# Edge one-hot compares moved from Vector to GpSimd, and the edge-type lookup packed into one 24-row matmul per chunk

A Trainium2 kernel in raw Bass, reviewed for correctness before it was run.

## The reference

~~~python
import numpy as np
import jax
import jax.numpy as jnp
def _softmax(x, axis=-1):
    return jax.nn.softmax(x, axis=axis)
def _gelu(x):
    return jax.nn.gelu(x, approximate=True)
def _silu(x):
    return jax.nn.silu(x)
def _sigmoid(x):
    return jax.nn.sigmoid(x)
def _layernorm(x, axis=-1, eps=1e-05):
    m = jnp.mean(x, axis=axis, keepdims=True)
    v = jnp.var(x, axis=axis, keepdims=True)
    return (x - m) / jnp.sqrt(v + eps)
def _scatter_add(tgt, idx, src, axis=0):
    return tgt.at[idx].add(src)
def _segment_sum(src, seg, n):
    return jax.ops.segment_sum(src, seg, n)
kernel_name = 'mk_gnn_ffn_d1_gnn_r8_a18304'
def setup_inputs(seed: int=0):
    np.random.seed(seed)
    _w = jnp.asarray
    def _rec_inputs():
        import jax
        import jax.numpy as jnp
        _gk = jax.random.key(seed)
        x = -0.0002117 + 1 * jax.random.normal(jax.random.fold_in(_gk, 1), (1250, 512), jnp.float32)
        src = jax.random.randint(jax.random.fold_in(_gk, 2), (20000,), 0, 1250, jnp.int32)
        dst = jax.random.randint(jax.random.fold_in(_gk, 3), (20000,), 0, 1250, jnp.int32)
        _o = jnp.argsort(dst, stable=True)
        src = src[_o]
        dst = dst[_o]
        edge_type_8 = jax.random.randint(jax.random.fold_in(_gk, 12), (20000,), 0, 8, jnp.int32)
        edge_weight = jax.random.uniform(jax.random.fold_in(_gk, 13), (20000,), jnp.float32, 0.0, 0.999999)
        return (x, src, dst, edge_type_8, edge_weight)
    x, src, dst, edge_type_8, edge_weight = _rec_inputs()
    def _L0_gnn_setup():
        import jax, jax.numpy as jnp
        import numpy as np
        N, IN_DIM, H, D, E = (6250, 512, 8, 64, 100000)
        NEG_SLOPE = 0.2
        LN_EPS = 1e-05
        key = jax.random.key(seed)
        ks = jax.random.split(key, 8)
        x = jax.random.normal(ks[0], (N, IN_DIM), dtype=jnp.float32)
        edge_index = jax.random.randint(ks[1], (2, E), 0, N, dtype=jnp.int64)
        edge_type = jax.random.randint(ks[2], (E,), 0, 8, dtype=jnp.int64)
        edge_weight = jax.random.uniform(ks[3], (E,), dtype=jnp.float32)
        W = jax.random.normal(ks[4], (H * D, IN_DIM), dtype=jnp.float32) * (1.0 / np.sqrt(IN_DIM))
        a_src = jax.random.normal(ks[5], (H, D), dtype=jnp.float32) * (1.0 / np.sqrt(D))
        a_dst = jax.random.normal(ks[6], (H, D), dtype=jnp.float32) * (1.0 / np.sqrt(D))
        et_emb = jax.random.normal(ks[7], (8, H), dtype=jnp.float32)
        ln_gamma = jnp.ones((H * D,), dtype=jnp.float32)
        ln_beta = jnp.zeros((H * D,), dtype=jnp.float32)
        return {'x': x, 'edge_index': edge_index, 'edge_type': edge_type, 'edge_weight': edge_weight, 'W': W, 'a_src': a_src, 'a_dst': a_dst, 'et_emb': et_emb, 'ln_gamma': ln_gamma, 'ln_beta': ln_beta}
    _L0_gnn_all = _L0_gnn_setup()
    _L0_gnn_in = {k: v for k, v in _L0_gnn_all.items() if k in ('W', 'a_src', 'a_dst', 'et_emb', 'ln_gamma', 'ln_beta')}
    del _L0_gnn_all
    def _L0_ffn_setup():
        import jax, jax.numpy as jnp
        import numpy as np
        B, S, D = (1, 512, 512)
        E, K, H = (64, 2, 256)
        HS = 256
        EPS = 1e-05
        key = jax.random.key(seed)
        ks = jax.random.split(key, 16)
        n = lambda k, shp, s=0.02: jax.random.normal(k, shp, dtype=jnp.float32) * s
        return {'x': jax.random.normal(ks[0], (B, S, D), dtype=jnp.float32), 'Wg': n(ks[1], (E, D)), 'bg': n(ks[2], (E,)), 'gamma': 1.0 + n(ks[3], (E, D)), 'beta': n(ks[4], (E, D)), 'W1': n(ks[5], (E, D, H)), 'b1': n(ks[6], (E, H)), 'W3': n(ks[7], (E, D, H)), 'b3': n(ks[8], (E, H)), 'W2': n(ks[9], (E, H, D)), 'b2': n(ks[10], (E, D)), 'gs': 1.0 + n(ks[11], (D,)), 'bs': n(ks[11], (D,)), 'Ws1': n(ks[12], (D, HS)), 'bs1': n(ks[12], (HS,)), 'Ws3': n(ks[13], (D, HS)), 'bs3': n(ks[13], (HS,)), 'Ws2': n(ks[14], (HS, D)), 'bs2': n(ks[15], (D,))}
    _L0_ffn_all = _L0_ffn_setup()
    _L0_ffn_in = {k: v for k, v in _L0_ffn_all.items() if k in ('Wg', 'bg', 'gamma', 'beta', 'W1', 'b1', 'W3', 'b3', 'W2', 'b2', 'gs', 'bs', 'Ws1', 'bs1', 'Ws3', 'bs3', 'Ws2', 'bs2')}
    del _L0_ffn_all
    return {'x': x, 'src': src, 'dst': dst, 'edge_type_8': edge_type_8, 'edge_weight': edge_weight, 'L0_gnn_W': _L0_gnn_in['W'], 'L0_gnn_a_src': _L0_gnn_in['a_src'], 'L0_gnn_a_dst': _L0_gnn_in['a_dst'], 'L0_gnn_et_emb': _L0_gnn_in['et_emb'], 'L0_gnn_ln_gamma': _L0_gnn_in['ln_gamma'], 'L0_gnn_ln_beta': _L0_gnn_in['ln_beta'], 'L0_ffn_Wg': _L0_ffn_in['Wg'], 'L0_ffn_bg': _L0_ffn_in['bg'], 'L0_ffn_gamma': _L0_ffn_in['gamma'], 'L0_ffn_beta': _L0_ffn_in['beta'], 'L0_ffn_W1': _L0_ffn_in['W1'], 'L0_ffn_b1': _L0_ffn_in['b1'], 'L0_ffn_W3': _L0_ffn_in['W3'], 'L0_ffn_b3': _L0_ffn_in['b3'], 'L0_ffn_W2': _L0_ffn_in['W2'], 'L0_ffn_b2': _L0_ffn_in['b2'], 'L0_ffn_gs': _L0_ffn_in['gs'], 'L0_ffn_bs': _L0_ffn_in['bs'], 'L0_ffn_Ws1': _L0_ffn_in['Ws1'], 'L0_ffn_bs1': _L0_ffn_in['bs1'], 'L0_ffn_Ws3': _L0_ffn_in['Ws3'], 'L0_ffn_bs3': _L0_ffn_in['bs3'], 'L0_ffn_Ws2': _L0_ffn_in['Ws2'], 'L0_ffn_bs2': _L0_ffn_in['bs2']}
def reference(x, src, dst, edge_type_8, edge_weight, L0_gnn_W, L0_gnn_a_src, L0_gnn_a_dst, L0_gnn_et_emb, L0_gnn_ln_gamma, L0_gnn_ln_beta, L0_ffn_Wg, L0_ffn_bg, L0_ffn_gamma, L0_ffn_beta, L0_ffn_W1, L0_ffn_b1, L0_ffn_W3, L0_ffn_b3, L0_ffn_W2, L0_ffn_b2, L0_ffn_gs, L0_ffn_bs, L0_ffn_Ws1, L0_ffn_bs1, L0_ffn_Ws3, L0_ffn_bs3, L0_ffn_Ws2, L0_ffn_bs2):
    import jax
    import jax.numpy as jnp
    def _L0_gnn_ref(x, edge_index, edge_type, edge_weight, W, a_src, a_dst, et_emb, ln_gamma, ln_beta):
        import jax, jax.numpy as jnp
        import numpy as np
        N, IN_DIM, H, D, E = (6250, 512, 8, 64, 100000)
        NEG_SLOPE = 0.2
        LN_EPS = 1e-05
        n, h_, d_ = (x.shape[0], a_src.shape[0], a_src.shape[1])
        h = (x @ W.T).reshape(n, h_, d_)
        src, dst = (edge_index[0], edge_index[1])
        h_src = h[src]
        e_src = jnp.einsum('ehd,hd->eh', h_src, a_src)
        e_dst = jnp.einsum('ehd,hd->eh', h[dst], a_dst)
        e = jax.nn.leaky_relu(e_src + e_dst, NEG_SLOPE)
        e = e * (1.0 + et_emb[edge_type])
        e = e * edge_weight[:, None]
        e_max = jnp.zeros((n, h_), x.dtype).at[dst].max(e)
        e = jnp.exp(e - e_max[dst])
        e_sum = jnp.zeros((n, h_), x.dtype).at[dst].add(e)
        alpha = e / (e_sum[dst] + 1e-10)
        msg = h_src * alpha[:, :, None]
        out = jnp.zeros((n, h_, d_), x.dtype).at[dst].add(msg).reshape(n, h_ * d_)
        out = out + x
        mu = jnp.mean(out, axis=-1, keepdims=True)
        var = jnp.var(out, axis=-1, keepdims=True)
        return (out - mu) / jnp.sqrt(var + LN_EPS) * ln_gamma + ln_beta
    def _L0_ffn_ref(x, Wg, bg, gamma, beta, W1, b1, W3, b3, W2, b2, gs, bs, Ws1, bs1, Ws3, bs3, Ws2, bs2):
        import jax, jax.numpy as jnp
        import numpy as np
        B, S, D = (1, 512, 512)
        E, K, H = (64, 2, 256)
        HS = 256
        EPS = 1e-05
        shape = x.shape
        xt = x.reshape(-1, D)
        T = xt.shape[0]
        scores = jax.nn.sigmoid(xt @ Wg.T + bg)
        w, idx = jax.lax.top_k(scores, K)
        w = w / w.sum(-1, keepdims=True)
        cw = jnp.zeros((T, E), xt.dtype).at[jnp.arange(T)[:, None], idx].add(w)
        mu = xt.mean(-1, keepdims=True)
        var = ((xt - mu) ** 2).mean(-1, keepdims=True)
        nx = (xt - mu) * jax.lax.rsqrt(var + EPS)
        W1p = gamma[:, :, None] * W1
        b1p = b1 + jnp.einsum('ed,edh->eh', beta, W1)
        W3p = gamma[:, :, None] * W3
        b3p = b3 + jnp.einsum('ed,edh->eh', beta, W3)
        h1 = jnp.einsum('td,edh->eth', nx, W1p) + b1p[:, None, :]
        h3 = jnp.einsum('td,edh->eth', nx, W3p) + b3p[:, None, :]
        h = jax.nn.silu(h1) * h3
        hw = h * cw.T[:, :, None]
        y = jnp.einsum('eth,ehd->td', hw, W2) + cw @ b2
        nxs = nx * gs + bs
        hs = jax.nn.silu(nxs @ Ws1 + bs1) * (nxs @ Ws3 + bs3)
        z = hs @ Ws2 + bs2
        return (y + z).reshape(shape)
    edge_index = jnp.stack([src, dst])
    x = x + _L0_gnn_ref(_layernorm(x, axis=-1), edge_index, edge_type_8, edge_weight, L0_gnn_W, L0_gnn_a_src, L0_gnn_a_dst, L0_gnn_et_emb, L0_gnn_ln_gamma, L0_gnn_ln_beta)
    x = x + _L0_ffn_ref(_layernorm(x, axis=-1)[None], L0_ffn_Wg, L0_ffn_bg, L0_ffn_gamma, L0_ffn_beta, L0_ffn_W1, L0_ffn_b1, L0_ffn_W3, L0_ffn_b3, L0_ffn_W2, L0_ffn_b2, L0_ffn_gs, L0_ffn_bs, L0_ffn_Ws1, L0_ffn_bs1, L0_ffn_Ws3, L0_ffn_bs3, L0_ffn_Ws2, L0_ffn_bs2)[0]
    return x
_drawn_inputs = setup_inputs
def setup_inputs(seed=0):
    import zlib
    import numpy as np
    out = dict(_drawn_inputs(seed))
    spreads = {'L0_gnn_ln_gamma': (1.0, 0.2), 'L0_gnn_ln_beta': (0.0, 0.1)}
    factors = {'L0_ffn_Wg': 4.011,
     'L0_ffn_bg': 8.0,
     'L0_ffn_gamma': 8.0,
     'L0_ffn_beta': 8.0,
     'L0_ffn_W1': 4.63,
     'L0_ffn_b1': 52.723,
     'L0_ffn_W3': 4.533,
     'L0_ffn_b3': 52.431,
     'L0_ffn_W2': 4.537,
     'L0_ffn_b2': 63.704,
     'L0_ffn_gs': 35.102,
     'L0_ffn_bs': 35.935,
     'L0_ffn_Ws1': 3.263,
     'L0_ffn_bs1': 64.0,
     'L0_ffn_Ws3': 3.195,
     'L0_ffn_bs3': 64.0,
     'L0_ffn_Ws2': 3.208,
     'L0_ffn_bs2': 45.072}
    for name, (base, spread) in spreads.items():
        noise = np.random.default_rng([zlib.crc32(name.encode()), seed]).standard_normal(out[name].shape)
        drawn = base * np.exp(spread * noise) if base else spread * noise
        out[name] = jnp.asarray(drawn.astype(out[name].dtype))
    for name, factor in factors.items():
        out[name] = (out[name] * factor).astype(out[name].dtype)
    return out
~~~

## The kernel before

This version passed the check below.

Parts that the change does not touch are left out, as marked.

~~~python
from contextlib import ExitStack
import concourse.bass as bass
from concourse import mybir
F32 = mybir.dt.float32
BF16 = mybir.dt.bfloat16
I32 = mybir.dt.int32
U32 = mybir.dt.uint32
ALU = mybir.AluOpType
ACT = mybir.ActivationFunctionType
AX_X = mybir.AxisListType.X
P = 128
EPS = 1e-5
TOKENS = 80
def gnn_moe_kernel(nc, x, src, dst, etype, eweight, W, a_src, a_dst, et_emb, ln_gamma, ln_beta,
                   Wg, bg, gamma, beta, W1, b1, W3, b3, W2, b2, gs, bs, Ws1, bs1, Ws3, bs3, Ws2, bs2, out):
    N, D = x.shape
    NE = src.shape[0]
    H, HD = a_src.shape
    TY = et_emb.shape[0]
    NT = -(-N // P)
    NPAD = NT * P
    LAST = N - (NT - 1) * P
    A = D // P
    GE = 2 * P
    NG = -(-NE // GE)
    NC = 2 * NG
    NX = NT - 1
    NI = NG + NX
    NCX = 2 * NI
    EPAD = NC * P
    PADNODE = NPAD - 1
    IB = 8
    SLOTS = 2 * IB
    ITER = NI // IB
    assert NI % IB == 0
    RW = GE + 2
    FULLC = NE // P
    REST = NE - FULLC * P
    NEX, _, HF = W1.shape
    M = HF // P
    TS = TOKENS
    NOV = (2 * N) // TS
    NTILE = NEX + NOV
    LNG = [(0, 3), (3, 6), (6, 8), (8, NT)]
    ROUND = 1.5 * 2 ** 23
    HV = H - 3
    NSH = -(-NPAD // 512)
    U = 4
    NIT = NEX // U
    SKIP = 1 << 20
    assert NT + 2 < NIT - 1
    BESIDE = {0: (("down", 1), ("down", 2)), 1: (("up", 4),), 2: (("up", 5),), 3: (("down", 3), ("down", 4)),
              4: (("cw", 0), ("cw", 1)), 5: (("cw", 2), ("down", 5)), 6: (("down", 6), ("down", 7)),
              7: (("down", 8), ("down", 9))}
    SPARE = (1, 7)
    def beside(e, kind):
        return sum(1 for g in range(e) for k, _ in BESIDE.get(g, ()) if k == kind)
    nx_d = nc.dram_tensor("nx_rows", [NPAD, D], F32).ap()
    y_d = nc.dram_tensor("y_rows", [2 * NPAD, D], F32).ap()
    h_d = nc.dram_tensor("h_rows", [NPAD, D], F32).ap()
    bkey_d = nc.dram_tensor("edge_keys", [3, EPAD], BF16).ap()
    with ExitStack() as ctx:
        ctx.enter_context(nc.allow_non_contiguous_dma(reason="a few hundred single elements of small inputs"))
        def sb(name, shape, dt=F32):
            return ctx.enter_context(nc.sbuf_tensor(name, shape, dt))
        def sem(name):
            return ctx.enter_context(nc.semaphore(name))
        arena = sb("arena", [P, 17500])
        class Carver:
            def __init__(self, buf, size):
                self.buf, self.size, self.at = buf, size, 0
            def __call__(self, shape, dt=F32):
                n = 1
                for d in shape[1:]:
                    n *= d
                words = (n * (2 if dt == BF16 else 4) + 3) // 4
                a = self.buf[0:shape[0], self.at:self.at + words]
                self.at += words
                assert self.at <= self.size, (self.at, self.size)
                if dt != F32:
                    a = a.bitcast(dt)[:, 0:n]
                if len(shape) > 2:
                    names = " ".join(f"d{k}" for k in range(1, len(shape)))
                    a = a.rearrange(f"p ({names}) -> p {names}", **{f"d{k}": shape[k] for k in range(1, len(shape))})
                return a
        first = Carver(arena, 17500)
        ps = ctx.enter_context(nc.psum_tensor("ps", [P, 8, 512], F32))
# ... lines 88 to 90 left out
        spare = sb("spare", [P, 16])
        iota_p = sb("iota_p", [P, 1])
        x_sb = sb("x_sb", [P, NT, D])
        xn = sb("xn", [P, NT, D])
        xT = sb("xT", [P, A, NPAD])
        acc = sb("acc", [P, NT, D])
        accs = sb("accs", [P, NT, H])
        stats = sb("stats", [P, NT, 6])
        mv = sb("mv", [P, NT, 2])
        rstd = sb("rstd", [P, NT])
        ring = sb("ring", [P, SLOTS, D])
        W_sb = first([P, A, D])
        WT = first([P, A, D])
        attn = first([P, 2, A])
        ablk = first([P, A * 2 * H])
        V = first([P, A, 2 * H])
        tab = first([P, 2, NT * H])
        tabr = first([P, 2 * NT * H])
        tab3 = first([P, 3, 2, NT * H], BF16)
        emb = first([TY, H])
        embr = first([TY, H])
        emb3 = first([TY, 3, H], BF16)
        erow = first([P, 2, 4, P], I32)
        erowf = first([P, 2, 4, P])
        ecol = sb("ecol", [P, 4, NC])
        hi = first([P, 2, NC], I32)
        hif = first([P, 2, NC])
        sel_hi = first([P, 2, NC, NT])
        srcx = sb("srcx", [P, NCX], U32)
        dloc = sb("dloc", [P, NCX])
        e_c = sb("e_c", [P, NC, H])
        p_c = sb("p_c", [P, NCX, H])
        PIECE = 10
        keys = first([P, 2, 3, PIECE * P], BF16)
        prod = first([P, 5 * 2 * NT * H])
        S = sb("S", [P, 4, P])
        idx_stage = sb("idx_stage", [P, 2, IB], U32)
# ... lines 128 to 230 left out
        PIECES = [(q * PIECE, min(PIECE, NC - q * PIECE)) for q in range(-(-NC // PIECE))]
        GROUPS = []
        for q, (c0, n) in enumerate(PIECES):
            for c in range(c0, c0 + n, 5):
                GROUPS.append((q, c, min(5, c0 + n - c)))
        KP = NE // 160
        @block.sync
        def _(sp):
            sp.wait_ge(s("erow_pad"), 1)
            for k, a in enumerate((src, dst, etype, eweight.bitcast(I32))):
                sp.dma_start(erow[:, 0, k, :], a[0:P * P].rearrange("(c e) -> c e", e=P)).then_inc(s("erow_in"), 16)
                sp.dma_start(erow[0:FULLC - P, 1, k, :],
                             a[P * P:FULLC * P].rearrange("(c e) -> c e", e=P)).then_inc(s("erow_in"), 16)
                sp.dma_start(erow[FULLC - P:FULLC - P + 1, 1, k, 0:REST],
                             a[FULLC * P:NE].rearrange("(a e) -> a e", a=1)).then_inc(s("erow_in"), 16)
            for k, a in enumerate((src, dst, etype)):
                sp.dma_start(kint[0:KP, k, :], a.rearrange("(p j) -> p j", j=160)).then_inc(s("key_in"), 16)
            sp.wait_ge(s("x_pad"), 1)
            for t in range(0, NT - 1, 3):
                sp.dma_start(x_sb[:, t:t + 3, :], x_main[:, t:t + 3, :]).then_inc(s("x_in"), 16)
            sp.dma_start(x_sb[0:LAST, NT - 1, :], x[(NT - 1) * P:N, :]).then_inc(s("x_in"), 16)
            sp.wait_ge(s("key_ready"), 3)
            for k in range(3):
                sp.dma_start(ek[k, 0:NE].rearrange("(p j) -> p j", j=160), kb[0:KP, k, :]).then_inc(s("key_out"), 16)
            sp.dma_start(ek[:, NE:EPAD], kpad[:, :]).then_inc(s("key_out"), 16)
            sp.wait_ge(s("key_out"), 64)
            for q, (c0, n) in enumerate(PIECES):
                if q >= 2:
                    sp.wait_ge(s("pe_sel"), sum(1 for g in GROUPS if g[0] <= q - 2))
                for k in range(3):
                    rows = P if k < 2 else TY
                    sp.dma_start(keys[0:rows, q % 2, k, 0:n * P],
                                 bass.AP(tensor=ek.tensor, offset=k * EPAD + c0 * P, ap=[[0, rows], [1, n * P]])
                                 ).then_inc(s(f"keys_landed{q % 2}"), 16)
            for t in range(NT):
                sp.wait_ge(s("act_h"), t + 1)
                sp.dma_start(h_d[t * P:(t + 1) * P, :], ring[:, t, :]).then_inc(s("h_out"), 16)
            sp.wait_ge(s("e_done"), 1)
            sp.wait_ge(s("dx_read"), 1)
            for o, i in ((gam[:, :], gamma[:, :]), (bet[:, :], beta[:, :]), (bb1[:, 0, :], b1[:, :]),
                         (bb1[:, 1, :], b3[:, :]), (wg[:, :], Wg[:, :]), (b2a[0:NEX, :], b2[:, :]),
                         (b2a[NEX:NEX + 1, :], bs2.rearrange("(a d) -> a d", a=1)),
                         (bg_b[:, :], bass.AP(tensor=bg.tensor, offset=0, ap=[[0, P], [1, NEX]])),
                         (lnp[:, 0, :], bass.AP(tensor=ln_gamma.tensor, offset=0, ap=[[0, P], [1, D]])),
                         (lnp[:, 1, :], bass.AP(tensor=ln_beta.tensor, offset=0, ap=[[0, P], [1, D]])),
                         (sg[:, 0, :], gs.rearrange("(p a) -> p a", a=A)), (sg[:, 1, :], bs.rearrange("(p a) -> p a", a=A)),
# ... lines 277 to 291 left out
            sp.wait_ge(s("pe_item"), NI)
            for k, w in enumerate((Ws1, Ws3)):
                sp.dma_start(ws13[:, k, :, :].rearrange("p a h -> p (a h)"),
                             w.rearrange("(p a) h -> p (a h)", a=A)).then_inc(s("sh_in"), 16)
# ... lines 296 to 319 left out
            for t in range(NT):
                if t >= 4:
                    sp.wait_ge(s("out_ready"), t - 3)
                rows = P if t < NT - 1 else LAST
                sp.dma_start(yin[0:rows, t % 4, :, :].rearrange("p k d -> p (k d)"), yv[t, 0:rows, :]).then_inc(s(f"y_in{t % 4}"), 16)
        @block.gpsimd
        def _(pool):
# ... lines 327 to 333 left out
            pool.memset(ones[:, :], 1.0)
            pool.iota(iota_p[:, :], pattern=[[0, 1]], base=0, channel_multiplier=1,
                      allow_small_or_imprecise_dtypes=True)
            pool.iota(iota_row[:, :], pattern=[[1, P]], base=0, channel_multiplier=0,
                      allow_small_or_imprecise_dtypes=True).then_inc(s("const"), 1)
            pool.memset(tri[:, :], 1.0)
            pool.memset(real[:, :], 1.0).then_inc(s("tri_done"), 1)
            pool.memset(far[:, :], 0.0).then_inc(s("tri_done"), 1)
            pool.wait_ge(s("tri_done"), 2)
            pool.affine_select(out=tri[:, :], in_=tri[:, :], compare_op=ALU.is_gt, fill=0.0, base=0,
                               pattern=[[1, P]], channel_multiplier=-1).then_inc(s("tri_done"), 1)
            pool.affine_select(out=real[:, :], in_=real[:, :], compare_op=ALU.is_gt, fill=0.0, base=LAST,
                               pattern=[[0, 1]], channel_multiplier=-1).then_inc(s("tri_done"), 1)
            pool.affine_select(out=far[:, :], in_=far[:, :], compare_op=ALU.is_gt, fill=1.0e6, base=LAST,
                               pattern=[[0, 1]], channel_multiplier=-1).then_inc(s("tri_done"), 1)
            pool.iota(payload[:, :, :], pattern=[[2 * P, NT], [1, 2]], base=1, channel_multiplier=2,
                      allow_small_or_imprecise_dtypes=True).then_inc(s("tri_done"), 1)
            pool.wait_ge(s("srcx_done"), 1)
            pool.wait_ge(s("h_out"), 16 * NT)
            def settle(k):
                pool.tensor_tensor(spare[:, k:k + 1], iota_p[:, :], iota_p[:, :], ALU.add)
            def body(i, first):
                for half in range(2):
                    if not first:
                        for k in range(half * IB, (half + 1) * IB):
                            pool.wait_ge(landed[k], 16 * i)
                        pool.wait_ge(s("pe_item"), IB * (i - 1) + half * IB // 2 + 2)
                        settle(12 + half)
                    pool.tensor_copy(idx_stage[:, half, :], srcx[:, bass.ds(SLOTS * i + IB * half, IB)]
                                     ).then_inc(s("stage"), 1)
                    pool.wait_ge(s("stage"), 2 * i + half + 1)
                    settle(14 + half)
                    for k in range(IB):
                        slot = half * IB + k
                        if not first and k == 4:
                            pool.wait_ge(s("pe_item"), IB * (i - 1) + slot // 2 + 2)
                            settle(slot // 4)
                        pool.indirect_dma_start(
                            out=ring[:, slot, :], out_offset=None, in_=h_d[:, :],
                            in_offset=bass.IndirectOffsetOnAxis(ap=idx_stage[:, half, k:k + 1], axis=0)
                        ).then_inc(landed[slot], 16)
            body(0, True)
            pool.wait_ge(s("pe_m"), 1)
            pool.memset(acc[:, :, :], 0.0).then_inc(s("acc_zero"), 1)
# ... lines 378 to 393 left out
            divide(1)
            for g in range(len(LNG)):
                times_gamma(g)
                if g + 2 < len(LNG):
                    divide(g + 2)
            pool.wait_ge(s("slots_done"), 1)
# ... lines 400 to 412 left out
            def experts(i, first, last):
# ... lines 414 to 416 left out
                if not last:
                    for u in range(U):
                        pool.wait_ge(xg_landed[u], 16 * i + 16)
                    pool.tensor_tensor(spare[:, 0:1], iota_p[:, :], iota_p[:, :], ALU.add)
                    pool.tensor_copy(stage_g[:, :], slot_tab[:, bass.ds(U * i + U, U), 0])
                elif not first:
                    pool.tensor_tensor(spare[:, 0:1], iota_p[:, :], iota_p[:, :], ALU.add)
                pool.tensor_copy(stage_s[:, :], slot_tab[:, bass.ds(U * i, U), 1]).then_inc(s("stage_s"), 1)
                pool.wait_ge(s("stage_s"), i + 1)
                settle(1)
                for u in range(U):
# ... lines 428 to 433 left out
                    scatter(u, u, y_out[u])
            experts(0, True, False)
            with pool.Fori(1, NIT - 1) as i:
                experts(i, False, False)
            experts(NIT - 1, False, True)
            for u in range(U):
                pool.wait_ge(y_out[u], 16 * NIT)
            n = pool.value_load(nover_i[0:1, 0:1], min_val=0, max_val=NOV)
            with pool.If(n > 0):
                with pool.Fori(0, n) as j:
# ... lines 444 to 446 left out
                    pool.tensor_copy(stage_s[:, 0:1], slot_tab[:, bass.ds(NEX + j, 1), 1]).then_inc(s("ov_stage"), 1)
                    pool.wait_ge(s("ov_stage"), j + 1)
                    settle(11)
                    gather(0, s("ov_g"))
                    pool.wait_ge(s("ov_step"), 7 * j + 7)
                    settle(12)
                    scatter(0, 0, s("ov_s"))
                    pool.wait_ge(s("ov_s"), 16 * j + 16)
                    pool.tensor_tensor(spare[:, 13:14], iota_p[:, :], iota_p[:, :], ALU.add).then_inc(s("ov_end"), 1)
            pool.nop().then_inc(s("y_all"), 1)
        @block.scalar
        def _(act):
            act.dma_start(W_sb[:, :, :], W.rearrange("(t p) d -> p t d", p=P)).then_inc(s("w_in"), 16)
            act.dma_start(attn[:, 0, :], a_src.rearrange("h d -> (h d)").rearrange("(t p) -> p t", p=P)).then_inc(s("small_in"), 16)
            act.dma_start(attn[:, 1, :], a_dst.rearrange("h d -> (h d)").rearrange("(t p) -> p t", p=P)).then_inc(s("small_in"), 16)
            act.dma_start(emb[:, :], et_emb[:, :]).then_inc(s("small_in"), 16)
            act.dma_start(low[:, :], bass.AP(tensor=dst.tensor, offset=0, ap=[[0, 1], [GE, NG]])).then_inc(s("small_in"), 16)
            act.wait_ge(s("dx_pad"), 1)
            act.dma_start(dx_i[1:NG - 1, :], bass.AP(tensor=dst.tensor, offset=GE - 1, ap=[[GE, NG - 2], [1, RW]])).then_inc(s("dx_in"), 16)
            act.dma_start(dx_i[0:1, 1:RW], dst[0:RW - 1].rearrange("(a e) -> a e", a=1)).then_inc(s("dx_in"), 16)
            act.dma_start(dx_i[NG - 1:NG, 0:NE - (NG - 1) * GE + 1],
                          dst[(NG - 1) * GE - 1:NE].rearrange("(a e) -> a e", a=1)).then_inc(s("dx_in"), 16)
            act.wait_ge(s("ln_scr"), 1)
            act.activation(rstd[:, :], rstd[:, :], ACT.Sqrt).then_inc(s("ln1_std"), 1)
            for a in range(A):
                act.wait_ge(s("pe_wt"), a + 1)
                act.copy(WT[:, a, :], ps[:, 6 + a % 2, :]).then_inc(s("act_wt"), 1)
            act.wait_ge(s("pe_v"), 1)
            act.copy(V[:, :, :].rearrange("p a h -> p (a h)"), ps[:, 3, 0:A * 2 * H]).then_inc(s("v_done"), 1)
            for t in range(NT):
                act.wait_ge(s("pe_xt"), t + 1)
# ... lines 478 to 490 left out
            def body(i, first):
                for k in range(SLOTS):
# ... lines 493 to 496 left out
                    o.then_inc(s("act_msg"), 1)
            body(0, True)
            act.wait_ge(s("px_in"), 16 * NX)
            with act.Fori(1, ITER) as i:
# ... lines 501 to 531 left out
            def shared_gate(k):
# ... lines 533 to 535 left out
                if k:
                    act.wait_ge(s("hs_done"), k)
                act.activation(sil[:, 0:c], ps[:, 4 if k < 4 else SPARE[0], 0:c], ACT.Silu, bias=sbias[:, 0, m:m + 1]).then_inc(s("act_sh"), 1)
            G = len(LNG)
            for step in range(G + 3):
# ... lines 541 to 566 left out
            def experts(i, lo, z=False):
                for u in range(U):
# ... lines 569 to 572 left out
                    if U * lo + u >= 1:
                        act.wait_ge(s("pe_y"), U * i + u)
                        if U * lo + u - 1 >= U:
                            act.wait_ge(y_out[(u - 1) % U], 16 * i if u else 16 * i - 16)
                        out_rows((u - 1) % U, 6, "y_ready")
                    if lo < 2:
                        for n, (kind, k) in enumerate(BESIDE[U * lo + u]):
                            if kind == "up":
                                shared_gate(k)
                            elif kind == "cw":
                                act.wait_ge(s("pe_cwT"), k + 1)
                                c0, c1 = 512 * k, min(512 * k + 512, NPAD)
                                act.copy(cwT[0:NEX, c0:c1], ps[0:NEX, SPARE[n], 0:c1 - c0]).then_inc(s("cwT_done"), 1)
                    if z and u == 0:
                        if lo >= 3:
# ... lines 588 to 610 left out
            for t in range(NT):
                act.wait_ge(s("out_ready"), t + 1)
                rows = P if t < NT - 1 else LAST
                act.dma_start(out[t * P:t * P + rows, :], x_sb[0:rows, t, :]).then_inc(s("stored"), 16)
            act.wait_ge(s("stored"), 16 * NT)
        @block.tensor
        def _(pe):
            def T(o, i, n=P):
                return pe.transpose(o, i, ident[0:n, 0:n])
            pe.wait_ge(s("const"), 1)
            pe.wait_ge(s("erow_f"), 1)
            for k in range(4):
# ... lines 623 to 646 left out
            pe.wait_ge(s("srcx_done"), 1)
            pe.matmul(ps[:, 6, 0:NX], ones[:, :], cnt[:, :], start=True, stop=True)
            pe.matmul(ps[:, 6, 64:64 + NG], ones[0:1, :], lowf[:, :], start=True, stop=True).then_inc(s("pe_low"), 1)
            pe.wait_ge(s("v_done"), 1)
            for t in range(NT):
# ... lines 652 to 656 left out
            def h_tile(t):
                if t == 0:
                    pe.wait_ge(s("act_wt"), A)
                else:
                    pe.wait_ge(s("act_h"), t)
                for a in range(A):
# ... lines 663 to 665 left out
            pe.wait_ge(s("tab_done"), 1)
            pe.wait_ge(s("emb_done"), 1)
            pe.wait_ge(s("dve_low"), 1)
            for g, (q, c0, n) in enumerate(GROUPS):
                if g == 0 or GROUPS[g - 1][0] != q:
                    pe.wait_ge(s("hot"), q + 1)
                if g >= 2:
                    pe.wait_ge(s("sel_read"), g - 1)
                for side in range(2):
                    for c in range(c0, c0 + n):
                        oh = keys[:, q % 2, side, (c - PIECES[q][0]) * P:(c - PIECES[q][0] + 1) * P]
                        for r in range(3):
                            o = pe.matmul(ps[:, 2 * (g % 2) + side, (c - c0) * NT * H:(c - c0 + 1) * NT * H], oh,
                                          tab3[:, r, side, :], start=(r == 0), stop=(r == 2))
                for c in range(c0, c0 + n):
                    oh = keys[0:TY, q % 2, 2, (c - PIECES[q][0]) * P:(c - PIECES[q][0] + 1) * P]
                    for r in range(3):
                        o = pe.matmul(ps[:, 4 + c // 64, (c % 64) * H:(c % 64 + 1) * H], oh, emb3[:, r, :],
                                      start=(r == 0), stop=(r == 2))
                o.then_inc(s("pe_sel"), 1)
                if g % 3 == 2 and g // 3 < NT:
                    h_tile(g // 3)
            pe.wait_ge(s("e_done"), 1)
            for b in range(4):
                for k in range(4):
                    h, q = (4 * b + k) // 2, (4 * b + k) % 2
                    o = T(ps[0:NG, b, k * P:(k + 1) * P], e_c[:, q::2, h])
                o.then_inc(s("pe_er"), 1)
            pe.wait_ge(s("ends_done"), 1)
            for k in range(4):
                o = T(ps[0:H, 4, k * NG:(k + 1) * NG], ends[:, k, :], NG)
            o.then_inc(s("pe_ends"), 1)
            pe.wait_ge(s("carry_done"), 1)
            T(ps[0:NG, 5, 0:H], carry[:, 0, 0:NG], H)
# ... lines 700 to 705 left out
            def body(i, first):
                for j in range(IB):
                    if not (first and j < 4):
                        pe.wait_ge(s("acc_done"), IB * i + j - 3)
                    for u in range(2):
# ... lines 711 to 719 left out
                    o.then_inc(s("pe_item"), 1)
            body(0, True)
            pe.wait_ge(s("px_in"), 16 * NX)
            with pe.Fori(1, ITER) as i:
                body(i, False)
            LGB = (2, 3, 6, 7)
# ... lines 726 to 750 left out
            def shared_up(k):
# ... lines 752 to 754 left out
                for w, read in ((0, "act_sh"), (1, "hs_done")):
                    if k:
                        pe.wait_ge(s(read), k)
                    for a in range(A):
                        o = pe.matmul(ps[:, 4 + w if k < 4 else SPARE[w], 0:c], ws13[:, w, a, m * P:(m + 1) * P],
                                      nxs[:, a, 0:c], start=(a == 0), stop=(a == A - 1))
                    o.then_inc(s("pe_sh1" if w == 0 else "pe_sh3"), 1)
            pe.wait_ge(s("param_done"), 1)
            late = LNG[-1][0]
# ... lines 764 to 776 left out
            for t0, t1 in ((0, 8), (8, NT)):
                o = ps[:, 6 + t0 // 8, 0:(t1 - t0) * NEX]
                pe.matmul(o, tri[:, :], hits[:, t0:t1, :].rearrange("p t e -> p (t e)"), start=True, stop=False)
                pe.matmul(o, ones[:, :], before[:, t0:t1, :].rearrange("p t e -> p (t e)"), start=False, stop=True)
            pe.matmul(ps[:, 7, 2 * NEX:3 * NEX], ones[:, :], before[:, NT, :], start=True, stop=True).then_inc(s("pe_rank"), 1)
            shared_up(1)
            shared_up(2)
# ... lines 784 to 824 left out
            def experts(i, lo, last, z=False):
                for u in range(U):
# ... lines 827 to 833 left out
                    if not (last and u == U - 1):
                        v_ = (u + 1) % U
                        pe.wait_ge(xg_landed[v_], 16 * i + (16 if v_ else 32))
                        turn(v_, 0, "pe_xgT")
                    if U * lo + u >= 1:
# ... lines 839 to 844 left out
                    if z and u == 1:
                        pe.wait_ge(s("z_staged"), i - 1)
                        pe.matmul(ps[:, 1, :], zc[:, :], b2a[:, :], start=True, stop=True).then_inc(s("pe_z"), 1)
            pe.wait_ge(xg_landed[0], 16)
            turn(0, 0, "pe_xgT")
# ... lines 850 to 853 left out
            with pe.Fori(2, NT + 2) as i:
                experts(i, 2, False, z=True)
            with pe.Fori(NT + 2, NIT - 1) as i:
                experts(i, 2, False)
            experts(NIT - 1, NIT - 1, True)
            pe.wait_ge(s("hT_done"), NEX)
            pe.wait_ge(s("y_ready"), NEX - 1)
# ... lines 861 to 864 left out
            with pe.If(n > 0):
                with pe.Fori(0, n) as j:
# ... lines 867 to 869 left out
                    pe.wait_ge(s("ov_w"), 48 * j + 48)
                    up(0, 0, 2, None, "ov_step")
                    pe.wait_ge(s("ov_step"), 7 * j + 5)
                    down(0, 0, 6, "ov_step")
        @block.vector
        def _(v):
            chain = [0]
            def link(ins):
                chain[0] += 1
                ins.then_inc(s("dve"), 1)
                v.wait_ge(s("dve"), chain[0])
            v.memset(x_sb[96:P, NT - 1, :], 0.0).then_inc(s("x_pad"), 1)
            v.wait_ge(s("key_in"), 48)
            v.tensor_single_scalar(kint[0:KP, 0, :], kint[0:KP, 0, :], P - 1, op=ALU.bitwise_and)
            link(v.tensor_single_scalar(kint[0:KP, 1, :], kint[0:KP, 1, :], P - 1, op=ALU.bitwise_and))
            v.tensor_copy(kb[0:KP, :, :], kint[0:KP, :, :]).then_inc(s("key_ready"), 1)
            v.memset(kpad[:, :], float(PADNODE % P)).then_inc(s("key_ready"), 1)
            v.nop().then_inc(s("key_ready"), 1)
            v.wait_ge(s("erow_in"), 16 * 12)
            v.tensor_copy(erowf[:, 0, 0:3, :], erow[:, 0, 0:3, :])
            v.tensor_copy(erowf[:, 0, 3, :], erow[:, 0, 3, :].bitcast(F32))
            v.tensor_copy(erowf[0:32, 1, 0:3, :], erow[0:32, 1, 0:3, :])
            v.tensor_copy(erowf[0:32, 1, 3, :], erow[0:32, 1, 3, :].bitcast(F32)).then_inc(s("erow_f"), 1)
            v.wait_ge(s("small_in"), 64)
            link(v.memset(ablk[:, :], 0.0))
            for side in range(2):
                for half in range(2):
                    rows = slice(64 * half, 64 * half + 64)
                    o = side * H + half
                    last = v.tensor_copy(ablk[rows, o:o + 3 * (2 * H + 2) + 1:2 * H + 2], attn[rows, side, :])
            last.then_inc(s("ablk_done"), 1)
            def split(parts, value, rest):
                link(v.tensor_copy(parts[0], value))
                link(v.tensor_tensor(rest, value, parts[0], ALU.subtract))
                link(v.tensor_copy(parts[1], rest))
                link(v.tensor_tensor(rest, rest, parts[1], ALU.subtract))
                link(v.tensor_copy(parts[2], rest))
            link(v.tensor_scalar(emb[:, :], emb[:, :], 1.0, None, ALU.add))
            split([emb3[:, r, :] for r in range(3)], emb[:, :], embr[:, :])
            v.nop().then_inc(s("emb_done"), 1)
            v.wait_ge(s("x_in"), 64)
            for t in range(NT):
                o = v.bn_stats(stats[:, t, :], x_sb[:, t, :])
            link(o)
            for t in range(NT):
                o = v.bn_aggr(mv[:, t, :], stats[:, t, :])
            link(o)
            v.tensor_scalar(rstd[:, :], mv[:, :, 1], EPS, None, ALU.add).then_inc(s("ln_scr"), 1)
            v.wait_ge(s("ln1_std"), 1)
            link(v.reciprocal(rstd[:, :], rstd[:, :]))
            for t in range(NT):
                v.tensor_scalar(xn[:, t, :], x_sb[:, t, :], mv[:, t, 0:1], rstd[:, t:t + 1],
                                ALU.subtract, ALU.mult).then_inc(s("ln1"), 1)
            v.wait_ge(s("pe_erow"), 1)
            v.tensor_copy(ecol[:, 0:2, :], ps[:, 4, 0:2 * NC].rearrange("p (k c) -> p k c", k=2))
            link(v.tensor_copy(ecol[:, 2:4, :], ps[:, 5, 0:2 * NC].rearrange("p (k c) -> p k c", k=2)))
            v.wait_ge(s("const"), 1)
            link(v.tensor_single_scalar(low[:, :], low[:, :], 7, op=ALU.arith_shift_right))
            v.tensor_copy(lowf[:, :], low[:, :])
            v.tensor_copy(witem[:, 0:NG], low[:, :])
            for w in range(NX):
                v.memset(witem[:, NG + w:NG + w + 1], w + 1)
                link(v.tensor_scalar(cmp[:, :], ecol[:, 1, :], float(P * (w + 1)), 0.0, ALU.is_lt, ALU.add,
                                     accum_out=cnt[:, w:w + 1]))
            v.tensor_copy(srcx[:, 0:NC], ecol[:, 0, :])
# ... lines 935 to 939 left out
            v.tensor_tensor(sel_hi[:, :, :, :].rearrange("p s c a -> p (s c) a"),
                            hif[:, :, :].rearrange("p s c -> p (s c)").unsqueeze(2).to_broadcast([P, 2 * NC, NT]), ib, ALU.is_equal)
            v.wait_ge(s("pe_low"), 1)
            link(v.tensor_copy(start_i[:, :], ps[:, 6, 0:NX]))
            v.tensor_single_scalar(grp[:, :], start_i[:, :], 8, op=ALU.arith_shift_right)
            link(v.tensor_single_scalar(rem[:, :], start_i[:, :], GE - 1, op=ALU.bitwise_and))
            link(v.tensor_scalar(shift[:, :], rem[:, :], 0.0, 1.0e6, ALU.is_equal, ALU.mult))
            for w in range(NX):
                o = v.tensor_scalar(shift[:, w:w + 1], shift[:, w:w + 1], float(P * (w + 1)), None, ALU.add)
            link(o)
            lo2 = ps[:, 6, 64:64 + NG].unsqueeze(2).to_broadcast([P, NG, 2])
            v.scalar_tensor_tensor(out=dloc[:, 0:NC].rearrange("p (g u) -> p g u", u=2), in0=lo2, scalar=-float(P),
                                   in1=ecol[:, 1, :].rearrange("p (g u) -> p g u", u=2), op0=ALU.mult,
                                   op1=ALU.add).then_inc(s("dve_low"), 1)
            for w in range(NX):
                g = v.value_load(grp[0:1, w:w + 1], min_val=0, max_val=NG - 1)
                c = NC + 2 * w
                v.tensor_copy(srcx[:, c:c + 2], ecol[:, 0, bass.ds(2 * g, 2)])
                v.tensor_scalar(dloc[:, c:c + 2], ecol[:, 1, bass.ds(2 * g, 2)], shift[:, w:w + 1], None, ALU.subtract)
            v.nop().then_inc(s("srcx_done"), 1)
            v.wait_ge(s("dx_in"), 48)
            link(v.tensor_copy(dx[:, :], dx_i[:, :]))
            link(v.tensor_tensor(eq[:, 1:RW], dx[:, 1:RW], dx[:, 0:RW - 1], ALU.is_equal))
            link(v.tensor_reduce(allsame[:, :], eq[:, 2:GE + 1], AX_X, ALU.min))
            for h in range(H):
                v.tensor_scalar(ends[:, 2, h:h + 1], eq[:, 1:2], allsame[:, 0:1], None, ALU.mult)
                v.tensor_scalar(ends[:, 3, h:h + 1], eq[:, RW - 1:RW], allsame[:, 0:1], None, ALU.mult)
            v.wait_ge(s("pe_tab"), 1)
            pt = ps[:, 2, 0:NT * 2 * H].rearrange("p (a s h) -> p s a h", a=NT, s=2)
            link(v.tensor_copy(tab[:, :, :].rearrange("p s (a h) -> p s a h", a=NT), pt))
            tf = tab[:, :, :].rearrange("p s k -> p (s k)")
            split([tab3[:, r, :, :].rearrange("p s k -> p (s k)") for r in range(3)], tf, tabr[:, :])
            v.nop().then_inc(s("tab_done"), 1)
            def hot(q):
                c0, n = PIECES[q]
                v.wait_ge(s(f"keys_landed{q % 2}"), 48 * (q // 2 + 1))
                v.tensor_scalar(keys[:, q % 2, 0:2, 0:n * P], keys[:, q % 2, 0:2, 0:n * P], iota_p[:, 0:1], None, ALU.is_equal)
                v.tensor_scalar(keys[0:TY, q % 2, 2, 0:n * P], keys[0:TY, q % 2, 2, 0:n * P], iota_p[0:TY, 0:1], None,
                                ALU.is_equal).then_inc(s("hot"), 1)
            hot(0)
            for g, (q, c0, n) in enumerate(GROUPS):
                if g + 1 < len(GROUPS) and GROUPS[g + 1][0] != q:
                    hot(q + 1)
                v.wait_ge(s("pe_sel"), g + 1)
                pr = prod[:, 0:n * 2 * NT * H].rearrange("p (c s a h) -> p s c a h", c=n, s=2, a=NT)
                for side in range(2):
                    o = v.tensor_tensor(pr[:, side, :, :, :],
                                        ps[:, 2 * (g % 2) + side, 0:n * NT * H].rearrange("p (c a h) -> p c a h", c=n, a=NT),
                                        sel_hi[:, side, c0:c0 + n, :].unsqueeze(3).to_broadcast([P, n, NT, H]), ALU.mult)
                    o.then_inc(s("dve"), 1)
                    chain[0] += 1
                v.wait_ge(s("dve"), chain[0])
                v.nop().then_inc(s("sel_read"), 1)
                link(v.tensor_reduce(e_c[:, c0:c0 + n, :],
                                     prod[:, 0:n * 2 * NT * H].rearrange("p (c k h) -> p c h k", c=n, h=H), AX_X, ALU.add))
            ef = e_c[:, :, :].rearrange("p c h -> p (c h)")
            link(v.scalar_tensor_tensor(out=ef, in0=ef, scalar=0.2, in1=ef, op0=ALU.mult, op1=ALU.max))
            for b in range(3):
                c0, c1 = 64 * b, min(64 * b + 64, NC)
                o = v.tensor_tensor(e_c[:, c0:c1, :].rearrange("p c h -> p (c h)"),
                                    ps[:, 4 + b, 0:(c1 - c0) * H], e_c[:, c0:c1, :].rearrange("p c h -> p (c h)"), ALU.mult)
            link(o)
            v.tensor_tensor(e_c[:, :, :], e_c[:, :, :], ecol[:, 3, :].unsqueeze(2).to_broadcast([P, NC, H]),
# ... lines 1003 to 1100 left out
            def gnn_sum(g):
                add_and_stats(g, acc, xn, "divided" if g else "divided0", LNG[0][1] if g else 0)
                b = slice(*LNG[g])
                v.tensor_scalar(rstd[:, b], mv[:, b, 1], EPS, None, ALU.add).then_inc(s("gnn_var"), 1)
            def gnn_scale(g):
                b = slice(*LNG[g])
# ... lines 1107 to 1136 left out
            def shared_hidden(k):
# ... lines 1138 to 1141 left out
                v.scalar_tensor_tensor(out=hsT[:, m, c0:c1], in0=ps[:, 5 if k < 4 else SPARE[1], 0:c1 - c0], scalar=sbias[:, 1, m:m + 1],
                                       in1=sil[:, 0:c1 - c0], op0=ALU.add, op1=ALU.mult).then_inc(s("hs_done"), 1)
            v.wait_ge(s("accs_done"), 1)
            for t in range(*LNG[0]):
# ... lines 1146 to 1149 left out
            G = len(LNG)
# ... lines 1151 to 1303 left out
_INS = ['x', 'src', 'dst', 'edge_type_8', 'edge_weight', 'L0_gnn_W', 'L0_gnn_a_src', 'L0_gnn_a_dst', 'L0_gnn_et_emb',
# ... lines 1305 to 1307 left out
def kernel(**inputs):
# ... lines 1309 to 1314 left out
    for name in _INS:
        a = _np.ascontiguousarray(inputs[name])
        arrays[f"in_{name}_dram"] = a
        args.append(nc.dram_tensor(f"in_{name}_dram", a.shape, _mybir.dt.from_np(a.dtype), kind="ExternalInput").ap())
    out = nc.dram_tensor("out_0_dram", (1250, 512), _mybir.dt.float32, kind="ExternalOutput").ap()
# ... lines 1320 to 1323 left out
~~~

## The change

The change takes the one-hot compares of the edge keys off the busy Vector engine and gives them to GpSimd, which is otherwise idle in that phase. It also loads `et_emb` three times onto 24 partitions and keeps one part of the three-way bf16 split on each block of eight rows. One K=24 matmul per edge chunk then replaces three accumulating K=8 matmuls. The result should be the same attention factors with less work on Vector and TensorE.

~~~diff
--- before.py
+++ after.py
@@ -106,11 +106,15 @@
         V = first([P, A, 2 * H])
         tab = first([P, 2, NT * H])
         tabr = first([P, 2 * NT * H])
         tab3 = first([P, 3, 2, NT * H], BF16)
-        emb = first([TY, H])
-        embr = first([TY, H])
-        emb3 = first([TY, 3, H], BF16)
+        emb = first([3 * TY, H])
+        embr = first([3 * TY, H])
+        emb3 = first([3 * TY, 3, H], BF16)
+        embp = first([3 * TY, H], BF16)
+        place = first([3 * TY, 3])
+        beyond = first([3 * TY, 2])
+        type_p = first([3 * TY, 1])
         erow = first([P, 2, 4, P], I32)
         erowf = first([P, 2, 4, P])
         ecol = sb("ecol", [P, 4, NC])
         hi = first([P, 2, NC], I32)
@@ -257,9 +261,9 @@
             for q, (c0, n) in enumerate(PIECES):
                 if q >= 2:
                     sp.wait_ge(s("pe_sel"), sum(1 for g in GROUPS if g[0] <= q - 2))
                 for k in range(3):
-                    rows = P if k < 2 else TY
+                    rows = P if k < 2 else 3 * TY
                     sp.dma_start(keys[0:rows, q % 2, k, 0:n * P],
                                  bass.AP(tensor=ek.tensor, offset=k * EPAD + c0 * P, ap=[[0, rows], [1, n * P]])
                                  ).then_inc(s(f"keys_landed{q % 2}"), 16)
             for t in range(NT):
@@ -347,8 +351,14 @@
             pool.affine_select(out=far[:, :], in_=far[:, :], compare_op=ALU.is_gt, fill=1.0e6, base=LAST,
                                pattern=[[0, 1]], channel_multiplier=-1).then_inc(s("tri_done"), 1)
             pool.iota(payload[:, :, :], pattern=[[2 * P, NT], [1, 2]], base=1, channel_multiplier=2,
                       allow_small_or_imprecise_dtypes=True).then_inc(s("tri_done"), 1)
+            pool.wait_ge(s("emb_done"), 1)
+            for q, (c0, n) in enumerate(PIECES):
+                pool.wait_ge(s(f"keys_landed{q % 2}"), 48 * (q // 2 + 1))
+                pool.tensor_scalar(keys[:, q % 2, 0:2, 0:n * P], keys[:, q % 2, 0:2, 0:n * P], iota_p[:, 0:1], None, ALU.is_equal)
+                pool.tensor_scalar(keys[0:3 * TY, q % 2, 2, 0:n * P], keys[0:3 * TY, q % 2, 2, 0:n * P], type_p[:, 0:1], None,
+                                   ALU.is_equal).then_inc(s("hot"), 1)
             pool.wait_ge(s("srcx_done"), 1)
             pool.wait_ge(s("h_out"), 16 * NT)
             def settle(k):
                 pool.tensor_tensor(spare[:, k:k + 1], iota_p[:, :], iota_p[:, :], ALU.add)
@@ -458,9 +468,10 @@
         def _(act):
             act.dma_start(W_sb[:, :, :], W.rearrange("(t p) d -> p t d", p=P)).then_inc(s("w_in"), 16)
             act.dma_start(attn[:, 0, :], a_src.rearrange("h d -> (h d)").rearrange("(t p) -> p t", p=P)).then_inc(s("small_in"), 16)
             act.dma_start(attn[:, 1, :], a_dst.rearrange("h d -> (h d)").rearrange("(t p) -> p t", p=P)).then_inc(s("small_in"), 16)
-            act.dma_start(emb[:, :], et_emb[:, :]).then_inc(s("small_in"), 16)
+            for r in range(3):
+                act.dma_start(emb[r * TY:(r + 1) * TY, :], et_emb[:, :]).then_inc(s("small_in"), 16)
             act.dma_start(low[:, :], bass.AP(tensor=dst.tensor, offset=0, ap=[[0, 1], [GE, NG]])).then_inc(s("small_in"), 16)
             act.wait_ge(s("dx_pad"), 1)
             act.dma_start(dx_i[1:NG - 1, :], bass.AP(tensor=dst.tensor, offset=GE - 1, ap=[[GE, NG - 2], [1, RW]])).then_inc(s("dx_in"), 16)
             act.dma_start(dx_i[0:1, 1:RW], dst[0:RW - 1].rearrange("(a e) -> a e", a=1)).then_inc(s("dx_in"), 16)
@@ -677,12 +688,10 @@
                         for r in range(3):
                             o = pe.matmul(ps[:, 2 * (g % 2) + side, (c - c0) * NT * H:(c - c0 + 1) * NT * H], oh,
                                           tab3[:, r, side, :], start=(r == 0), stop=(r == 2))
                 for c in range(c0, c0 + n):
-                    oh = keys[0:TY, q % 2, 2, (c - PIECES[q][0]) * P:(c - PIECES[q][0] + 1) * P]
-                    for r in range(3):
-                        o = pe.matmul(ps[:, 4 + c // 64, (c % 64) * H:(c % 64 + 1) * H], oh, emb3[:, r, :],
-                                      start=(r == 0), stop=(r == 2))
+                    oh = keys[0:3 * TY, q % 2, 2, (c - PIECES[q][0]) * P:(c - PIECES[q][0] + 1) * P]
+                    o = pe.matmul(ps[:, 4 + c // 64, (c % 64) * H:(c % 64 + 1) * H], oh, embp[:, :], start=True, stop=True)
                 o.then_inc(s("pe_sel"), 1)
                 if g % 3 == 2 and g // 3 < NT:
                     h_tile(g // 3)
             pe.wait_ge(s("e_done"), 1)
@@ -889,9 +898,9 @@
             v.tensor_copy(erowf[:, 0, 0:3, :], erow[:, 0, 0:3, :])
             v.tensor_copy(erowf[:, 0, 3, :], erow[:, 0, 3, :].bitcast(F32))
             v.tensor_copy(erowf[0:32, 1, 0:3, :], erow[0:32, 1, 0:3, :])
             v.tensor_copy(erowf[0:32, 1, 3, :], erow[0:32, 1, 3, :].bitcast(F32)).then_inc(s("erow_f"), 1)
-            v.wait_ge(s("small_in"), 64)
+            v.wait_ge(s("small_in"), 96)
             link(v.memset(ablk[:, :], 0.0))
             for side in range(2):
                 for half in range(2):
                     rows = slice(64 * half, 64 * half + 64)
@@ -905,8 +914,22 @@
                 link(v.tensor_tensor(rest, rest, parts[1], ALU.subtract))
                 link(v.tensor_copy(parts[2], rest))
             link(v.tensor_scalar(emb[:, :], emb[:, :], 1.0, None, ALU.add))
             split([emb3[:, r, :] for r in range(3)], emb[:, :], embr[:, :])
+            v.wait_ge(s("const"), 1)
+            p24 = iota_p[0:3 * TY, :]
+            v.tensor_scalar(beyond[:, 0:1], p24, float(TY), None, ALU.is_ge)
+            link(v.tensor_scalar(beyond[:, 1:2], p24, float(2 * TY), None, ALU.is_ge))
+            link(v.scalar_tensor_tensor(out=type_p[:, :], in0=beyond[:, 0:1], scalar=-float(TY), in1=p24, op0=ALU.mult, op1=ALU.add))
+            v.tensor_scalar(place[:, 0:1], beyond[:, 0:1], -1.0, 1.0, ALU.mult, ALU.add)
+            v.tensor_tensor(place[:, 1:2], beyond[:, 0:1], beyond[:, 1:2], ALU.subtract)
+            v.tensor_copy(place[:, 2:3], beyond[:, 1:2])
+            link(v.scalar_tensor_tensor(out=type_p[:, :], in0=beyond[:, 1:2], scalar=-float(TY), in1=type_p[:, :], op0=ALU.mult,
+                                        op1=ALU.add))
+            link(v.tensor_scalar(embp[:, :], emb3[:, 0, :], place[:, 0:1], None, ALU.mult))
+            for r in (1, 2):
+                link(v.scalar_tensor_tensor(out=embp[:, :], in0=emb3[:, r, :], scalar=place[:, r:r + 1], in1=embp[:, :],
+                                            op0=ALU.mult, op1=ALU.add))
             v.nop().then_inc(s("emb_done"), 1)
             v.wait_ge(s("x_in"), 64)
             for t in range(NT):
                 o = v.bn_stats(stats[:, t, :], x_sb[:, t, :])
@@ -969,18 +992,9 @@
             link(v.tensor_copy(tab[:, :, :].rearrange("p s (a h) -> p s a h", a=NT), pt))
             tf = tab[:, :, :].rearrange("p s k -> p (s k)")
             split([tab3[:, r, :, :].rearrange("p s k -> p (s k)") for r in range(3)], tf, tabr[:, :])
             v.nop().then_inc(s("tab_done"), 1)
-            def hot(q):
-                c0, n = PIECES[q]
-                v.wait_ge(s(f"keys_landed{q % 2}"), 48 * (q // 2 + 1))
-                v.tensor_scalar(keys[:, q % 2, 0:2, 0:n * P], keys[:, q % 2, 0:2, 0:n * P], iota_p[:, 0:1], None, ALU.is_equal)
-                v.tensor_scalar(keys[0:TY, q % 2, 2, 0:n * P], keys[0:TY, q % 2, 2, 0:n * P], iota_p[0:TY, 0:1], None,
-                                ALU.is_equal).then_inc(s("hot"), 1)
-            hot(0)
             for g, (q, c0, n) in enumerate(GROUPS):
-                if g + 1 < len(GROUPS) and GROUPS[g + 1][0] != q:
-                    hot(q + 1)
                 v.wait_ge(s("pe_sel"), g + 1)
                 pr = prod[:, 0:n * 2 * NT * H].rearrange("p (c s a h) -> p s c a h", c=n, s=2, a=NT)
                 for side in range(2):
                     o = v.tensor_tensor(pr[:, side, :, :, :],
~~~

## The check

The check is the build for the chip, then a run in the instruction-level simulator with its race detector on. The run must end, and the outputs must be finite and agree with the reference within bounds. The ways it can end:

A. it passes
B. a data race: two accesses to the same memory (SBUF, PSUM or DRAM) that nothing orders, a PSUM bank conflict among them
C. a semaphore race: a wait that different increments can meet, or an increment or clear that is not ordered with a wait and can change what the wait sees
D. deadlock or hang: instructions wait on each other for ever, whether the build finds the cycle, the simulator stops, or the run times out
E. NaN or inf turns up in an output or on the way
F. wrong values: finite, but they differ from the reference by more than the check allows
G. a read of memory that was never written or still holds another tile's data, or an access out of bounds
H. the build refuses the kernel: no space, an operand or instruction that the hardware rules do not allow, or a check of the builder such as low-precision accumulation
I. the chip stops the program with an error

## The review, before the run

**Engine support for the moved compare (least trusted).** `pool.tensor_scalar(keys[:, q % 2, 0:2, 0:n * P], ..., iota_p[:, 0:1], None, ALU.is_equal)` keeps the arguments the Vector call had: bf16 in and out, an fp32 `[P,1]` scalar, operands in SBUF. The visible GpSimd code uses `tensor_tensor`, `tensor_copy`, `iota`, `memset` and `affine_select`. No visible line shows this engine taking a pointer-scalar compare, so a build refusal is the main doubt. No PSUM operand is involved, so the rule of the Trainium skill's "GPSIMD Engine Reference" against PSUM access is kept.

**Ordering of `keys`.**
- SP refills buffer `q % 2` only after `pe_sel` covers every group of piece `q - 2`.
- GpSimd waits `48 * (q // 2 + 1)`, which is three DMAs of 16 per piece on each parity. With NC = 158 there are 16 pieces, eight per parity.
- TensorE waits `hot >= q + 1`, and `hot` is now raised only by GpSimd, once per piece.
- The chain DMA, compare, matmul, `pe_sel`, refill is closed.
- The first compare carries no increment of its own. The second follows it on the same engine and raises `hot`. The `const` increment already covers `ones` and `iota_p` in this way.

**Scalars read by GpSimd.** `iota_p` was written earlier by GpSimd, and the `tri_done` wait comes after it. The last write of `type_p` is inside `link`, before the `emb_done` nop, and GpSimd waits for `emb_done`. Each partition reads its own row, so nothing crosses cores.

**Deadlock.**
- Vector's earlier `const` wait is met by GpSimd before the new block.
- `emb_done` needs only input loads, early GpSimd memsets and `const`.
- Pieces 0 and 1 need no `pe_sel`, and later pieces need only older groups.
- GpSimd's next waits are `srcx_done` and `h_out`. `h_out` is produced only after SP has issued all key loads, so doing the compares first adds no cycle.

**Semaphore counts.** `small_in` receives two `attn` loads, three `emb` loads and `low`: 6 × 16 = 96, which matches the new wait. The names are unchanged.

**Packed table.**
- For partitions 0–7, 8–15 and 16–23, `beyond` is (0,0), (1,0) and (1,1).
- `place` is therefore (1,0,0), (0,1,0) and (0,0,1), and `type_p` is p, p−8 and p−16.
- All 24 rows of `emb` are loaded before `split`.
- `embp` adds one nonzero bf16 term to zeros, so it is exact.
- Each dependent step is linked, or is followed by a linked step before its value is read.
- All Vector operands start at partition 0. The writes at partitions 8 and 16 are DMAs.

**Key rows for types.** The DMA now fills `3 * TY` = 24 rows, the compare reads 24 and the matmul reads 24, so nothing unwritten is read. The padding key is 1279 % 128 = 127, which matches no type and gives zero.

**PSUM.** Each chunk still owns eight columns of bank `4 + c // 64`. One matmul with `start=True, stop=True` replaces a closed group of three. The Trainium skill's "PSUM — Partial Sum Buffer" page says a starting matmul clears bits and not data, so finished chunks in the bank survive. Earlier readers of banks 4 to 6 are still covered by `dve_low`.

**Numerics.** The same three parts are summed, inside one contraction instead of over three accumulations. A last-bit difference is the most to expect.

**Space and reuse.** The four new tensors take 4 + 3 + 2 + 1 = 10 words per partition. The visible carves reach about 15,300 of 17,500 words. The hidden ones add perhaps 1,500 to 2,200, so the assert in `Carver` probably holds, though the margin is not shown. Later tensors in the arena move up ten words. SP's visible parameter loads follow `e_done`, which is downstream of every compare through `pe_sel`. Hidden overlays and reuse of a name such as `place` cannot be ruled out.

Chances: A 81%, B 4%, C 1%, D 2%, E 1%, F 2%, G 1%, H 7%, I 1%.

Forecast: A

## The result

The version passed the check.

## Which parts matter

Each of these was run through the same check:

- the change without its part at lines 351 to 462 (from `pool.wait_ge(s("srcx_done"), 1)`) of the kernel before: was refused by the build ("AssertionError: in_.size() = 64, out.size() = 192 in_.shape = (8, 8), out.shape = (24, 8) /   line 1327, in kernel: gnn_moe_kernel(nc, *args, out) /   line 461, in gnn_moe_kernel: @block.scalar")
- the change without its part at lines 681 to 684 (from `oh = keys[0:TY, q % 2, 2, (c - PIECES[q][0]) * P:(c - PIECES[q][0] + 1`) of the kernel before: was refused by the build ("AssertionError: matmul contraction dimension (K) mismatch: lhsT has 8, rhs has 24 /   line 1336, in kernel: gnn_moe_kernel(nc, *args, out) /   line 627, in gnn_moe_kernel: @block.tensor")
- the change without its part at lines 909 to 982 (from `v.nop().then_inc(s("emb_done"), 1)`) of the kernel before: read memory that it had not written, or went out of bounds ("RuntimeError: Attempt to read data for sbuf tensor arena (id: 6) accessed memory that's uninitialized")

## Why

**What the run decides.** The build accepted `pool.tensor_scalar(...)` with a bf16 tensor, a per-partition scalar and `ALU.is_equal`. `Carver` raised no assertion. The race detector found nothing, and the values agreed. The rest is read from the code.

**The key buffers.** SP refills `keys[:, q % 2]` only after `sp.wait_ge(s("pe_sel"), sum(1 for g in GROUPS if g[0] <= q - 2))`. GpSimd waits `48 * (q // 2 + 1)`, three loads of 16 per piece on that parity. TensorE waits `pe.wait_ge(s("hot"), q + 1)`. The second load into a buffer cannot start before TensorE has finished the first piece, so no early increment can fill the count. NC is 158, which gives 16 pieces, 32 groups and 16 `hot` increments.

**Place of the GpSimd block.** It stands before `pool.wait_ge(s("h_out"), 16 * NT)`. `h_out` needs `h_tile(0)`, which TensorE issues after group 2. Group 2 belongs to piece 1 and needs `hot` at 2. Had the block been put below the `h_out` wait, GpSimd would stand at that wait with the `hot` increments behind it, and TensorE would wait for them for ever. Not run.

**The table.** `embp` and `type_p` are written inside `link`, so Vector has waited for them before `v.nop().then_inc(s("emb_done"), 1)`. A nop's increment is no completion signal, so with an unlinked last write of `embp` the `emb_done` wait alone would not order TensorE against it. Not run. Since `v.wait_ge(s("const"), 1)` comes before `emb_done`, GpSimd's wait also covers `iota_p`.

**The load count.** `small_in` now gets two `attn`, three `emb` and one `low` load, 96 in all. A wait left at 64 could pass with rows still in flight. Not run.

**Numbers.** For blocks 0–7, 8–15 and 16–23, `place` is (1,0,0), (0,1,0) and (0,0,1), and `type_p` folds to 0–7 each time. A key of 3 selects rows 3, 11 and 19, the three parts of one value. `embp` adds zeros to one bf16 part, so nothing is rounded. Without the fold, rows 8–23 would match no type and only the leading part would survive. Not run.

**PSUM.** Each chunk keeps its eight columns in bank `4 + c // 64`. One `start=True, stop=True` matmul leaves no open group whose bits the next start could clear.

**The parts left out.**
- Without the part at lines 351 to 462 the build reports `in_.size() = 64, out.size() = 192`, raised in the scalar block. One 8×8 load cannot fill the 24-row `emb`.
- Without the matmul part the build reports `lhsT has 8, rhs has 24`.
- Without the part at lines 909 to 982 nothing writes `embp` or `type_p`, and the run stops on an uninitialised read of `arena`. The message does not say which of the two was read first.

**Not settled.** These runs show that shapes and producers must change together. None tests a wait or the place of the GpSimd block: some waits went out with the parts, but each of these runs ended on a shape or an unwritten read. Whether the new version is faster is not shown.

## On a chip

Nothing shown says that GpSimd's bf16 compare with a per-partition scalar gives the simulator's result on silicon, or that the move saves time there. The Trainium skill's "GPSIMD Engine Reference" warns that consecutive Pool instructions do not order the eight cores. Between the two compares that hazard is absent by the code, because the second compare touches key plane 2 and reads nothing the first one wrote. `hot` is raised by the second compare alone, which covers 24 partitions; that its completion also covers the first compare's writes on all eight cores is not shown on a chip here.

## The review in hindsight

The review forecast A and was right. The step that decided it was following the key buffer round its whole loop, "The chain DMA, compare, matmul, `pe_sel`, refill is closed", together with the count "6 × 16 = 96".

Its largest doubt, a build refusal of the moved compare or a full arena, was reasonable from the lines printed. Those lines could not close it; the build did.

One point was left short. The review says that doing the compares first "adds no cycle", which is true. It does not say that the order is required: `h_out` depends on `h_tile(0)`, which depends on `hot`, so the reverse order would hang. Likewise, it ordered `iota_p` by the `tri_done` wait, where the `emb_done` wait covers it through Vector's `const` wait as well. Neither affects the forecast.

## What to carry to other kernels

When a producer moves to another engine, trace the full ring of waits and check what the new engine waits for before and after the moved block. A wait on something that depends on the block must stay below it. When an operand grows in rows, check its loads, the semaphore count if loads were added, the table built from it and the matmul's other operand. The runs above show a size mismatch, a contraction mismatch and an uninitialised read when one of these parts stays behind.
